# A change to a kernel

A Trainium2 kernel in raw Bass. Each change is traced through the code before it is run; then its result is given, and at the end why.

## The inputs

The reference program's inputs, by name, type and shape:

~~~text
x: float32 [32, 16, 256, 256]
L0_conv_weight: float32 [4, 16, 16, 3, 3]
L0_conv_attn_w1: float32 [4, 16]
L0_conv_attn_b1: float32 [4]
L0_conv_attn_w2: float32 [4, 4]
L0_conv_attn_b2: float32 [4]
L1_conv_weight: float32 [16, 16, 3, 3]
L2_conv_w_real: float32 [16, 16, 3, 3]
L2_conv_w_imag: float32 [16, 16, 3, 3]
L2_conv_b_real: float32 [16]
L2_conv_b_imag: float32 [16]
L3_conv_weight_int8: float32 [16, 16, 3, 3]
L3_conv_scale_weight: float32 [16]
L3_conv_bias: float32 [16]
~~~

## The kernel

This version passes the check below. Parts that the changes do not touch are left out, as marked.

~~~python
from contextlib import ExitStack
import numpy as np
import concourse.bass as bass
from concourse import mybir
T, C, H, W = 32, 16, 256, 256
R = 8
NB = H // R
CB = 4
NQ = NB // CB
PAIRS = NB // 2
PW = W + 2
K0 = 4
NK = W // 2 + 1
G4 = H // 4
FIN = 8
LEVELS = 127.0
AHEAD = 8
XSCALE, WSCALE = 64.0, 16.0
# ... lines 19 to 29 left out
def tables():
# ... lines 31 to 34 left out
    hh, c2, r4 = p // 64, p % 64 // 4, p % 4
    f, cf = p // 16, p % 16
    split = {}
# ... lines 38 to 49 left out
    kinds = np.stack([s == 0, s == 2, side == 0, side == 1], 1).astype(float)
# ... lines 51 to 84 left out
    def add(sel, fo, which, re_re, re_im, im_re, im_im):
# ... lines 86 to 107 left out
def hold(engine, sem, value, gate):
    engine.wait_ge(sem, value)
    engine.sem_inc(gate, 1)
# ... lines 111 to 114 left out
def steps(step, lag, n, ends):
    def body(u, last):
        for k in range(lag, n):
            step(u, k, False, last)
        for k in range(lag):
            step(u if last else u + 1, k + n if last else k, False, last)
        ends(u)
# ... lines 122 to 129 left out
def input_statistics(nc, gate, x, agg):
    COLS = H * W // R
    LOTS = 4
    xv = x.rearrange("t c (g r) w -> t (c g) (r w)", g=R)
    with ExitStack() as ctx:
        xs = ctx.enter_context(nc.sbuf_tensor("st_x", [128, LOTS, COLS // LOTS], F32))
        stats = ctx.enter_context(nc.sbuf_tensor("st_s", [128, 2, PAIRS, 6], F32))
        mv = ctx.enter_context(nc.sbuf_tensor("st_mv", [128, 2, 2], F32))
        loaded = [ctx.enter_context(nc.semaphore(f"st_loaded{i}")) for i in range(LOTS)]
# ... lines 139 to 151 left out
        def _(dve):
            dve.sem_inc(stats_done, PAIRS)
            dve.sem_inc(saved, 2)
            with dve.Fori(0, T // 2) as t2:
                for e in range(2):
                    t = t2 * 2 + e
                    dve.wait_ge(saved, t + 1)
                    for q in range(LOTS):
                        dve.wait_ge(loaded[q], (t + 1) * 16)
                        for j in range(each):
                            nc.vector.bn_stats(stats[:, e, each * q + j, :],
                                               xs[:, q, 512 * j:512 * j + 512]).then_inc(stats_done, 1)
# ... lines 164 to 168 left out
def group_parameters(nc, name, agg, eps, targets):
    n_t = len(targets)
    with ExitStack() as ctx:
        sums = ctx.enter_context(nc.sbuf_tensor(f"{name}_sums", [128, 2, T], F32))
# ... lines 173 to 176 left out
        ps = [ctx.enter_context(nc.psum_tensor(f"{name}_ps{i}", [128, 512], F32)) for i in range(n_t)]
        loaded = ctx.enter_context(nc.semaphore(f"{name}_loaded"))
        averaged = ctx.enter_context(nc.semaphore(f"{name}_averaged"))
        chain = ctx.enter_context(nc.semaphore(f"{name}_chain"))
# ... lines 181 to 183 left out
        def _(sp):
            load_all(sp, loaded, [(gw[:, i, 0:w.shape[1]], w) for i, (w, _, _) in enumerate(targets)])
        @block.vector
        def _(dve):
            nc.vector.memset(epst[:], eps).then_inc(chain, 1)
            nc.vector.tensor_copy(sums[:, 0, :], agg[:, :, 0]).then_inc(chain, 1)
            nc.vector.tensor_tensor(sums[:, 1, :], agg[:, :, 0], agg[:, :, 0], ALU.mult).then_inc(chain, 1)
            dve.wait_ge(chain, 3)
            nc.vector.tensor_tensor(sums[:, 1, :], sums[:, 1, :], agg[:, :, 1], ALU.add).then_inc(chain, 1)
            dve.wait_ge(averaged, n_t)
            for i, (w, n, _) in enumerate(targets):
# ... lines 195 to 197 left out
            for i, (w, n, _) in enumerate(targets):
                nc.vector.tensor_tensor(v[:n, i], m[:n, i, 0], m[:n, i, 0], ALU.mult).then_inc(chain, 1)
            dve.wait_ge(chain, 4 + 2 * n_t)
            for i, (w, n, _) in enumerate(targets):
                nc.vector.tensor_tensor(v[:n, i], m[:n, i, 1], v[:n, i], ALU.subtract).then_inc(chain, 1)
            dve.wait_ge(chain, 4 + 3 * n_t)
            for i, (w, n, _) in enumerate(targets):
                nc.vector.tensor_scalar(v[:n, i], v[:n, i], 0.0, None, ALU.max).then_inc(chain, 1)
            dve.wait_ge(rooted, n_t)
            for i, (w, n, par) in enumerate(targets):
                nc.vector.tensor_copy(par[:n, 0:T, 0], m[:n, i, 0]).then_inc(chain, 1)
                nc.vector.reciprocal(par[:n, 0:T, 1], v[:n, i]).then_inc(chain, 1)
            dve.wait_ge(chain, 4 + 6 * n_t)
            for i, (w, n, par) in enumerate(targets):
                nc.vector.tensor_scalar(par[:n, 0:T, 6], par[:n, 0:T, 1], XSCALE, None, ALU.mult).then_inc(chain, 1)
            dve.wait_ge(chain, 4 + 7 * n_t)
            for i, (w, n, par) in enumerate(targets):
                nc.vector.scalar_tensor_tensor(out=par[:n, 0:T, 7], in0=par[:n, 0:T, 0], scalar=-1.0,
                                               in1=par[:n, 0:T, 6], op0=ALU.mult, op1=ALU.mult).then_inc(chain, 1)
            dve.wait_ge(chain, 4 + 8 * n_t)
        @block.tensor
        def _(pe):
            pe.wait_ge(loaded, 16 * n_t)
            pe.wait_ge(chain, 4)
            for i, (w, n, _) in enumerate(targets):
                nc.tensor.matmul(ps[i][:n, 0:2 * T], gw[:, i, 0:n], sums[:].rearrange("p a t -> p (a t)"),
                                 start=True, stop=True).then_inc(averaged, 1)
        @block.scalar
        def _(act):
            act.wait_ge(chain, 4 + 4 * n_t)
            for i, (w, n, _) in enumerate(targets):
                nc.scalar.activation(v[:n, i], v[:n, i], ACT.Sqrt, bias=epst[:n, 0:1]).then_inc(rooted, 1)
def expert_attention(nc, agg, par, par16, t, w1, b1, w2, b2):
    with ExitStack() as ctx:
# ... lines 232 to 235 left out
        spread, means, pooled, hid, logit = sb("sp", [T, T * K0]), sb("mn", [128, T]), sb("po", [16, T]), \
# ... lines 237 to 240 left out
        ps = [ctx.enter_context(nc.psum_tensor(f"at_ps{i}", [128, 512], F32)) for i in range(4)]
        loaded = ctx.enter_context(nc.semaphore("at_loaded"))
# ... lines 243 to 249 left out
        def _(dve):
            nc.vector.tensor_copy(means[:], agg[:, :, 0]).then_inc(done, 1)
            dve.wait_ge(done, 2)
            nc.vector.tensor_tensor(pooled[:], ps[0][:16, 0:T], par16[:16, 0:T, 0], ALU.subtract).then_inc(done, 1)
            dve.wait_ge(done, 3)
            nc.vector.tensor_tensor(pooled[:], pooled[:], par16[:16, 0:T, 1], ALU.mult).then_inc(done, 1)
            dve.wait_ge(done, 7)
            nc.vector.tensor_tensor(logit[:], ps[2][:T, 0:4], b2r[:], ALU.add).then_inc(done, 1)
# ... lines 258 to 262 left out
            nc.vector.tensor_scalar(prob[:, 0, :], expo[:], inv[:, 0:1], None, ALU.mult).then_inc(done, 1)
            dve.wait_ge(done, 12)
            nc.vector.tensor_tensor(diag[:], spread[:].rearrange("a (t k) -> a t k", k=K0),
                                    prob[:].to_broadcast([T, T, 4]), ALU.mult).then_inc(done, 1)
            nc.vector.memset(ones[:], 1.0).then_inc(done, 1)
            dve.wait_ge(done, 15)
            nc.vector.tensor_copy(par[:, 0:T, 2:6], ps[3][:, 0:T * K0].rearrange("p (t k) -> p t k", k=K0)
# ... lines 270 to 291 left out
def build_weights(nc, name, out, w, kinds, t):
    with ExitStack() as ctx:
        rep = ctx.enter_context(nc.sbuf_tensor(f"{name}_rep", [128, kinds, 3, 3, C, 1], F32))
        hrep = ctx.enter_context(nc.sbuf_tensor(f"{name}_hrep", [128, kinds, C, 1], F32))
# ... lines 296 to 299 left out
        loaded = ctx.enter_context(nc.semaphore(f"{name}_loaded"))
        chain = ctx.enter_context(nc.semaphore(f"{name}_chain"))
# ... lines 302 to 315 left out
        def _(dve):
# ... lines 317 to 320 left out
            for k in range(kinds):
                for s in range(4):
                    if s == 3:
                        nc.vector.tensor_tensor(acc[:, 3], hrep[:, k].to_broadcast(full),
                                                hband[:].to_broadcast(full), ALU.mult).then_inc(chain, 1)
                        chained += 1
                    else:
                        for j in range(3):
                            to = acc[:, s] if j == 0 else tmp[:, j - 1]
                            nc.vector.tensor_tensor(to, rep[:, k, j, s].to_broadcast(full),
                                                    band[:, j].to_broadcast(full), ALU.mult).then_inc(chain, 1)
                        chained += 3
                        dve.wait_ge(chain, chained)
                        nc.vector.tensor_tensor(acc[:, s], acc[:, s], tmp[:, 0], ALU.add).then_inc(chain, 1)
                        chained += 1
                        dve.wait_ge(chain, chained)
                        nc.vector.tensor_tensor(acc[:, s], acc[:, s], tmp[:, 1], ALU.add).then_inc(chain, 1)
# ... lines 338 to 350 left out
def load_halo(dma, hs, x, t, circular, loaded):
    rows = x.rearrange("t c (b r) w -> t c r b w", r=R) if x.shape[1] == C else \
        x.rearrange("t (c r) b w -> t c r b w", r=R)
    for side in range(2):
        row = 0 if side else R - 1
        to, frm = (0, 1) if side else (1, 0)
        for s in range(3):
            p, cols = slice(2 * s + side, 128, R), slice(2 - s, 2 - s + W)
            dma(hs[p, to:to + NB - 1, cols], rows[t, :, row, frm:frm + NB - 1, :]).then_inc(loaded, 16)
            if circular:
                to_, frm_ = (NB - 1, 0) if side else (0, NB - 1)
                dma(hs[p, to_, cols], rows[t, :, row, frm_, :]).then_inc(loaded, 16)
def convolution(nc, gate, name, x, y, base, par, agg, t_, experts, circular, sums=None):
    n_blocks, n_halo = block_loads(x), 12 if circular else 6
    SLOTS, BANKS = 4, 4
# ... lines 366 to 371 stand in the diff
        def sem(n):
            return ctx.enter_context(nc.semaphore(f"{name}_{n}"))
        xs, hs, ys = sb("xs", [128, SLOTS, CB, PW]), sb("hs", [128, 2, NB, PW]), sb("ys", [128, SLOTS, CB, W])
        xf, hf = sb("xf", [128, 2, CB, PW]), sb("hf", [128, 2, CB, PW])
        xh, xl = sb("xh", [128, SLOTS, CB, PW], F16), sb("xl", [128, SLOTS, CB, PW], F16)
        hh, hl = sb("hh", [128, SLOTS, CB, PW], F16), sb("hl", [128, SLOTS, CB, PW], F16)
        wt = sb("wt", [128, 2, 2, 4, 128], F16)
        prod = sb("prod", [128, 4, 512])
        cur = sb("cur", [128, 2, FIN])
        kinds = sb("kinds", [128, 8])
        fill = sb("fill", [128, 2, 4])
        edge = sb("edge", [128, 4, NB, 1])
        stats, mv = sb("stats", [128, 2, PAIRS, 6]), sb("mv", [128, 2, 2])
        rowf = sb("rowf", [128, NB, 48]) if sums is not None else None
        ps = [ctx.enter_context(nc.psum_tensor(f"{name}_ps{i}", [128, 2, W], F32)) for i in range(BANKS)]
        ps_sum = [ctx.enter_context(nc.psum_tensor(f"{name}_psu{i}", [128, 512], F32)) for i in range(2)]
        consts, cleared = sem("consts"), sem("cleared")
        loaded = [sem(f"loaded{i}") for i in range(SLOTS)]
        halo_loaded = [sem(f"halo_loaded{i}") for i in range(2)]
        padded = sem("padded")
        halo_padded = sem("halo_padded")
        chain = sem("chain")
        weights = sem("weights")
        x_norm, h_norm = sem("x_norm"), sem("h_norm")
        x_high, h_high = sem("x_high"), sem("h_high")
        x_low, h_low = sem("x_low"), sem("h_low")
        conv_done = sem("conv_done")
        evac = sem("evac")
        stats_done = sem("stats_done")
        agg_done, saved = sem("agg_done"), sem("saved")
        stored = [sem(f"stored{i}") for i in range(SLOTS)]
        if sums is not None:
            summed = sem("summed")
            sums_out = sem("sums_out")
        block = ctx.enter_context(nc.Block())
        @block.sync
        def _(sp):
            pairs = [(kinds[:], t_["kinds"])]
# ... lines 410 to 416 stand in the diff
                    hold(sp, h_norm, (t - 1) * NQ + TWO, gate)
                    load_halo(sp.dma_start, hs[:, e], x, t, circular, halo_loaded[e])
                    for q in range(NQ):
                        hold(sp, evac, (t * NQ + q - SLOTS) * 2 + 2 + OUT, gate)
# ... lines 421 to 523 stand in the diff
            def row_sums(t, e, i):
                pe.wait_ge(evac, t * PAIRS + i + 1 + OUT)
                slot = i // 2 % SLOTS
                for b in range(2):
                    for half in range(2):
                        last = nc.tensor.matmul(
                            ps_sum[e][:, 48 * half:48 * half + 48],
                            ys[:, slot, 2 * (i % 2) + b, 128 * half:128 * half + 128], rowf[:, 2 * i + b, :],
                            start=(i == 0 and b == 0 and half == 0), stop=(i == PAIRS - 1 and b == 1),
                            skip_group_check=True)
                last.then_inc(summed, 1)
            with pe.Fori(0, T // 2) as t2:
                for e in range(2):
                    t = t2 * 2 + e
                    w_ = wt[:, 0 if circular else e]
                    pe.wait_ge(weights, t + 1)
                    if sums is not None:
                        pe.wait_ge(sums_out, t + 1)
                    for i in range(PAIRS):
                        q, slot, j = i // 2, i // 2 % SLOTS, i % 2
                        if j == 0:
                            pe.wait_ge(x_low, t * NQ + q + 1 + 2)
                            pe.wait_ge(h_low, t * NQ + q + 1 + 2)
                        pe.wait_ge(evac, t * PAIRS + i + 1 + OUT - BANKS)
                        for s in range(4):
                            hi, lo = (xh, xl) if s < 3 else (hh, hl)
# ... lines 550 to 552 left out
                            for n, (w, d) in enumerate(((0, hi), (0, lo), (1, hi))):
                                last = nc.tensor.matmul(ps[i % BANKS][:], w_[:, w, s, :], d,
                                                        start=s == 0 and n == 0, stop=s == 3 and n == 2)
                        last.then_inc(conv_done, 1)
                        if sums is not None and i > 1:
                            row_sums(t, e, i - 2)
                    if sums is not None:
                        row_sums(t, e, PAIRS - 2)
                        row_sums(t, e, PAIRS - 1)
        @block.scalar
        def _(act):
            act.sem_inc(h_norm, TWO)
            if sums is not None:
                act.sem_inc(sums_out, 2)
            for slot in range(SLOTS):
                act.sem_inc(stored[slot], 16)
            def high(u, k):
                e, q, slot, at = k // NQ, k % NQ, k % SLOTS, u * TWO + k
                t = u * 2 + e
                if q == 0:
                    act.wait_ge(halo_padded, t + 2)
                    act.wait_ge(weights, t + 1)
                act.wait_ge(h_low, at + 1)
                nc.scalar.activation(hf[:, k % 2], hs[:, e, CB * q:CB * q + CB], ACT.Identity,
# ... lines 577 to 583 stand in the diff
                slot, at = k % SLOTS, u * TWO + k
                act.wait_ge(evac, at * 2 + 2 + OUT)
                act.dma_start(y[u * 2 + k // NQ, :, CB * (k % NQ):CB * (k % NQ) + CB, :], ys[:, slot]
                              ).then_inc(stored[slot], 16)
            def keep_sums(u, k):
                if sums is not None and k % NQ == NQ - 1:
                    t = u * 2 + k // NQ
                    hold(act, summed, (t + 1) * PAIRS + OUT, gate)
                    nc.scalar.activation(sums[:, t, :], ps_sum[k // NQ][:, 0:96], ACT.Copy).then_inc(sums_out, 1)
            def step(u, k, first, last):
                stage(high, u, k, 0, first, TWO)
                stage(store, u, k, 3, first, TWO)
                stage(keep_sums, u, k, 3, first, TWO)
            body = steps(step, 3, TWO, lambda u: None)
            with act.Fori(0, T // 2 - 1) as u:
                body(u, False)
            body(T // 2 - 1, True)
            for slot in range(SLOTS):
                act.wait_ge(stored[slot], (T * 2 + 1) * 16)
            if sums is not None:
                act.wait_ge(sums_out, T + 2)
        @block.vector
        def _(dve):
            dve.sem_inc(evac, OUT)
            dve.sem_inc(stats_done, OUT)
            dve.sem_inc(saved, 2)
# ... lines 610 to 626 stand in the diff
                if q == 0:
                    dve.wait_ge(saved, t + 1)
                dve.wait_ge(stored[slot], (t * 2 + q // SLOTS + 1) * 16)
                if sums is not None:
                    dve.wait_ge(summed, at * 2 + 2)
                for j in range(2):
                    out = ys[:, slot, 2 * j:2 * j + 2, :]
                    dve.wait_ge(conv_done, at * 2 + j + 1 + FREE)
                    nc.vector.scalar_tensor_tensor(out=out, in0=ps[(2 * k + j) % BANKS][:],
                                                   scalar=1.0 / (XSCALE * WSCALE),
                                                   in1=xs[:, slot, 2 * j:2 * j + 2, 1:1 + W],
                                                   op0=ALU.mult, op1=ALU.add).then_inc(evac, 1)
                for j in range(2):
                    dve.wait_ge(evac, at * 2 + j + 1 + OUT)
                    nc.vector.bn_stats(stats[:, e, 2 * q + j, :], ys[:, slot, 2 * j:2 * j + 2, :]
# ... lines 642 to 647 left out
            def step(u, k, first, last):
# ... lines 649 to 651 left out
            body = steps(step, 2, TWO, lambda u: None)
            with dve.Fori(0, T // 2 - 1) as u:
                body(u, False)
            body(T // 2 - 1, True)
            dve.wait_ge(saved, T + 2)
def frequency_weights(nc, gate, mix, edge, bias_w, uoff, paru, wr, wi, b_re, b_im, t_):
    with ExitStack() as ctx:
# ... lines 659 to 669 left out
        loaded = ctx.enter_context(nc.semaphore("fw_loaded"))
        cleared = ctx.enter_context(nc.semaphore("fw_cleared"))
        chain = ctx.enter_context(nc.semaphore("fw_chain"))
        added = ctx.enter_context(nc.semaphore("fw_added"))
        summed = ctx.enter_context(nc.semaphore("fw_summed"))
        high = ctx.enter_context(nc.semaphore("fw_high"))
        low = ctx.enter_context(nc.semaphore("fw_low"))
# ... lines 677 to 679 left out
        def _(sp):
            for i, src in enumerate((wr, wi)):
                for ri in range(2):
                    for r4 in range(4):
                        sp.dma_start(w[64 * ri + r4:64 * ri + 64:4, i].rearrange("p a b x c y -> p (a b x c y)"),
                                     src).then_inc(loaded, 16)
                for j in range(8):
                    sp.dma_start(wu[16 * j:16 * j + 16, i].rearrange("p a b x c -> p (a b x c)"),
                                 src).then_inc(loaded, 16)
# ... lines 689 to 691 left out
            sp.wait_ge(cleared, 1)
            load_all(sp, loaded, [(bias_w[0:1, 48:64], b_re), (bias_w[1:2, 48:64], b_im)])
        @block.vector
        def _(dve):
            n = 0
            nc.vector.memset(bias_w[:], 0.0).then_inc(cleared, 1)
            dve.wait_ge(loaded, 16 * n_loads)
            for i in range(2):
                nc.vector.tensor_tensor(comb[:, i], w[:, i, 0], w[:, i, 2], ALU.add).then_inc(chain, 1)
                nc.vector.tensor_tensor(comb[:, 2 + i], w[:, i, 0], w[:, i, 2], ALU.subtract).then_inc(chain, 1)
# ... lines 702 to 706 left out
            for m, (re, im) in enumerate(sources):
                for s in range(3):
                    for x_, (src, mask, to) in enumerate(((re, 0, parts), (im, 1, tmp))):
                        nc.vector.tensor_tensor(to[:, m, s].rearrange("p (i o r) -> p i o r", i=2, r=4),
                                                src[:, s].to_broadcast(full), masks[:, mask].to_broadcast(full),
                                                ALU.mult).then_inc(chain, 1)
                        n += 1
            dve.wait_ge(chain, n)
            for m in range(3):
                nc.vector.tensor_tensor(parts[:, m], tmp[:, m], parts[:, m],
                                        ALU.subtract if m == 2 else ALU.add).then_inc(chain, 1)
            n += 3
            dve.wait_ge(chain, n)
            for s in range(3):
                for which in range(4):
                    src = wu[:, which % 2, 2 * (which // 2), s]
                    to = edge[:, s] if which == 0 else tmp[:, s, which - 1]
                    nc.vector.tensor_tensor(to.rearrange("p (a o) -> p a o", a=8),
                                            src.to_broadcast([128, 8, C]), emasks[:, which].to_broadcast([128, 8, C]),
                                            ALU.mult).then_inc(chain, 1)
                n += 4
            for which in range(1, 4):
                dve.wait_ge(chain, n)
                for s in range(3):
                    nc.vector.tensor_tensor(edge[:, s], edge[:, s], tmp[:, s, which - 1], ALU.add).then_inc(chain, 1)
                n += 3
            nc.vector.tensor_tensor(uoff[:], paru[:, 0:T, 0], paru[:, 0:T, 1], ALU.mult).then_inc(chain, 1)
            n += 1
            dve.wait_ge(chain, n)
            nc.vector.tensor_scalar(uoff[:], uoff[:], dc[:, 0:1], None, ALU.mult).then_inc(chain, 1)
            n += 1
            flat = [parts[:, m].rearrange("p s c -> p (s c)") for m in range(3)]
            dve.sem_inc(low, 2)
            with dve.Fori(0, G4 // LOT // 2) as i:
                for e in range(2):
                    lot = i * 2 + e
                    for j in range(LOT):
                        nc.vector.scalar_tensor_tensor(out=partial[:, j], in0=flat[1],
                                                       scalar=phase[:, 0, bass.ds(lot * LOT + j, 1)],
                                                       in1=flat[0], op0=ALU.mult, op1=ALU.add).then_inc(added, 1)
                    hold(dve, added, (lot + 1) * LOT, gate)
                    hold(dve, low, lot + 1, gate)
                    for j in range(LOT):
                        last = nc.vector.scalar_tensor_tensor(out=total[:, e, j], in0=flat[2],
                                                              scalar=phase[:, 1, bass.ds(lot * LOT + j, 1)],
                                                              in1=partial[:, j], op0=ALU.mult, op1=ALU.add)
                    last.then_inc(summed, 1)
# ... lines 754 to 757 left out
        def _(act):
            with act.Fori(0, G4 // LOT // 2) as i:
                for e in range(2):
                    lot = i * 2 + e
                    hold(act, summed, lot + 1, gate)
                    nc.scalar.activation(mix[:, 0, bass.ds(lot * LOT, LOT), :], total[:, e], ACT.Copy
                                         ).then_inc(high, 1)
        @block.gpsimd
        def _(pool):
            with pool.Fori(0, G4 // LOT // 2) as i:
                for e in range(2):
                    lot = i * 2 + e
                    hold(pool, high, lot + 1, gate)
                    nc.gpsimd.tensor_tensor(mix[:, 1, bass.ds(lot * LOT, LOT), :], total[:, e],
                                            mix[:, 0, bass.ds(lot * LOT, LOT), :], ALU.subtract).then_inc(low, 1)
def frequency_layer(nc, gate, x, y, par, paru, uoff, sums, mix, edge, bias_w, agg, high, low, t_):
    xv = x.rearrange("t (c h r) b w -> t h c r (b w)", h=2, r=4)
    yv = y.rearrange("t (c h r) b w -> t h c r (b w)", h=2, r=4)
    SLOTS = 4
    FREE = 2 * SLOTS
    COLS = NK + 1
    with ExitStack() as ctx:
# ... lines 780 to 783 left out
        xs, ys = sb("xs", [128, SLOTS, CB, W]), sb("ys", [128, SLOTS, CB, W])
        adds_h, adds_l = sb("adds_h", [128, NB, 128], F16), sb("adds_l", [64, NB, 128], F16)
# ... lines 786 to 802 left out
        consts, cleared = sem("consts"), sem("cleared")
        loaded = [sem(f"loaded{i}") for i in range(SLOTS)]
        stored = [sem(f"stored{i}") for i in range(SLOTS)]
        normed = sem("normed")
        x_high, x_low = sem("x_high"), sem("x_low")
# ... lines 808 to 821 left out
        def _(sp):
            def flat(v):
                return v.rearrange("p a w -> p (a w)")
            load_all(sp, consts, [(ident16[:], t_["ident16"]), (brow[:], t_["bias_rows"]),
# ... lines 826 to 837 left out
        def _(pe):
# ... lines 839 to 843 left out
            def transpose(t, k):
                pe.wait_ge(x_low, t * PAIRS + k + 1 + 2)
                pe.wait_ge(t_evac, t * PAIRS + k + 1)
                for part in range(2):
                    for b in range(2):
                        for half in range(2):
                            at = 256 * b + 128 * half
                            last = nc.tensor.matmul(ps_t[:, part, at:at + 128],
# ... lines 852 to 854 left out
            def transform(t, k):
                pe.wait_ge(t_evac, t * PAIRS + k + 2)
                pe.wait_ge(z_low, t * PAIRS + k + 1)
                for b in range(2):
                    for half in range(2):
                        for n, (d, w) in enumerate(PASSES):
                            last = nc.tensor.matmul(ps_d[:, 256 * b:256 * b + 256], xt[:, k % 2, d, b, half, :],
# ... lines 862 to 864 left out
            def mixing(t, k):
                pe.wait_ge(z_low, t * PAIRS + k + 2)
                pe.wait_ge(y_low, t * PAIRS + k + 1)
                for b in range(2):
                    bank = ps_m[:, k % 2, 256 * b:256 * b + 256].rearrange("k (i h m) -> k i h m", i=2, h=2)
                    for h in range(2):
# ... lines 871 to 876 left out
                        for s in range(2):
                            for n, (d, w) in enumerate(PASSES):
                                last = nc.tensor.matmul(bank[0:1, 1, h, :], z[:, k % 2, d, b, h, 128 + s:129 + s],
# ... lines 880 to 882 left out
            def inverse(t, k):
# ... lines 884 to 887 left out
                for b in range(2):
# ... lines 889 to 895 left out
                    last = nc.tensor.matmul(to, adds_l[:, 2 * k + b, :], cpq[0:64, bass.ds((t % 2) * W, W)],
                                            start=False, stop=True)
                last.then_inc(i_done, 1)
            def edges(t, part):
                if part == 0:
                    pe.wait_ge(u_in, t + 1)
                    for half in range(2):
                        last = nc.tensor.matmul(ps_c[0:48, 0:W], ut[:, 48 * half:48 * half + 48], dft[:, half, :],
                                                start=half == 0, stop=half == 1)
                    last.then_inc(u_dft, 1)
                elif part == 1:
# ... lines 907 to 910 left out
                    for s in range(2):
                        last = nc.tensor.matmul(ps_c[0:1, 320:384], zu[:, 128 + s:129 + s], edge[:, s, 0:64],
# ... lines 913 to 929 left out
            body = steps(step, 4, PAIRS, lambda t: None)
# ... lines 931 to 934 left out
        def _(act):
# ... lines 936 to 939 left out
            def high(t, k):
# ... lines 941 to 948 left out
            def spectra(t, k):
                act.wait_ge(d_done, t * PAIRS + k + 1 + 2)
                act.wait_ge(m_done, t * PAIRS + k + 1)
                for h in range(2):
                    src = ps_d[64 * h:64 * h + 64, :].rearrange("p (b f) -> p b f", b=2)
                    nc.scalar.activation(z[0:64, k % 2, 0, :, h, 1:1 + NK], src[:, :, 0:NK], ACT.Copy,
                                         scale=ZSCALE / (XSCALE * DSCALE))
                    last = nc.scalar.activation(z[64:128, k % 2, 0, :, h, 2:NK], src[:, :, NK:W], ACT.Copy,
# ... lines 957 to 1008 left out
            body = steps(step, 5, PAIRS, lambda t: None)
# ... lines 1010 to 1023 left out
        def _(dve):
# ... lines 1025 to 1039 left out
            def spectra(t, k):
                dve.wait_ge(z_high, t * PAIRS + k + 1)
                for h in range(2):
                    src = ps_d[64 * h:64 * h + 64, :].rearrange("p (b f) -> p b f", b=2)
                    low_part([z[0:64, k % 2, i, :, h, 1:1 + NK] for i in range(2)], src[:, :, 0:NK],
                             ZSCALE / (XSCALE * DSCALE))
                    last = low_part([z[64:128, k % 2, i, :, h, 2:NK] for i in range(2)], src[:, :, NK:W],
# ... lines 1047 to 1091 left out
            body = steps(step, 4, PAIRS, ends)
# ... lines 1093 to 1095 left out
def quantiser(nc, par, pars, high, low, out_scale, out_bias, wq, wq16, scale_w, bias_w, t_):
    with ExitStack() as ctx:
# ... lines 1098 to 1102 left out
        ps = [ctx.enter_context(nc.psum_tensor(f"qz_ps{i}", [128, 512], F32)) for i in range(2)]
        loaded = ctx.enter_context(nc.semaphore("qz_loaded"))
        chain = ctx.enter_context(nc.semaphore("qz_chain"))
# ... lines 1106 to 1146 left out
def quantised_convolution(nc, gate, x, y, wq, par, out_scale, out_bias, t_):
    yv = y.rearrange("t c (b r) w -> t b c (r w)", r=R)
    SLOTS, BANKS = 4, 4
    FREE = 2 * NQ
    with ExitStack() as ctx:
# ... lines 1152 to 1155 left out
        xs, hs, ys = sb("xs", [128, SLOTS, CB, W]), sb("hs", [128, 2, NB, PW]), sb("ys", [128, SLOTS, CB, W])
        xf, hf = sb("xf", [128, 2, CB, W]), sb("hf", [128, 2, CB, PW])
        xq, hq = sb("xq", [128, 2, CB, PW], BF16), sb("hq", [128, 2, CB, PW], BF16)
        kinds = sb("kinds", [128, 8])
        ps = [ctx.enter_context(nc.psum_tensor(f"qc_ps{i}", [128, 2, W], F32)) for i in range(BANKS)]
        consts, cleared = sem("consts"), sem("cleared")
        loaded = [sem(f"loaded{i}") for i in range(SLOTS)]
        halo_loaded = [sem(f"halo_loaded{i}") for i in range(2)]
# ... lines 1164 to 1166 left out
        chain = sem("chain")
        conv_done = sem("conv_done")
# ... lines 1169 to 1173 left out
        def _(sp):
# ... lines 1175 to 1193 left out
            body = steps(step, 3, FREE, lambda u: None)
# ... lines 1195 to 1242 left out
        def _(dve):
# ... lines 1244 to 1247 left out
            per = 2 * NQ + 2 + NQ
# ... lines 1249 to 1277 left out
        def _(pe):
            pe.sem_inc(conv_done, 4)
            with pe.Fori(0, T) as t:
                for q in range(NQ):
                    pe.wait_ge(quant, t * NQ + q + 1)
                    for j in range(2):
                        pe.wait_ge(evac, (t * NQ + q) * 2 + j + 1)
                        for s in range(4):
                            rhs = xq[:, q % 2, 2 * j:2 * j + 2, s:s + W] if s < 3 else \
                                hq[:, q % 2, 2 * j:2 * j + 2, 1:1 + W]
                            last = nc.tensor.matmul(ps[(2 * q + j) % BANKS][:], wq[:, 0, s, :], rhs,
                                                    start=s == 0, stop=s == 3)
                        last.then_inc(conv_done, 1)
def network(nc, a, t, out):
# ... lines 1292 to 1295 left out
    with ExitStack() as ctx:
# ... lines 1297 to 1299 left out
        par, pars, paru = sb("par", [128, T + 1, FIN]), sb("pars", [128, T + 1, FIN]), sb("paru", [128, T + 1, FIN])
        par16 = sb("par16", [16, T + 1, FIN])
        sums = sb("sums", [128, T, 96])
        high, low = sb("high", [128, T]), sb("low", [128, T])
        out_scale, out_bias = sb("out_scale", [128, 1]), sb("out_bias", [128, 1])
        cleared = ctx.enter_context(nc.semaphore("par_cleared"))
        gate = ctx.enter_context(nc.semaphore("gate"))
# ... lines 1307 to 1315 left out
        with nc.sbuf_tensor("base0", [128, K0, 4, 128], F32) as base:
# ... lines 1317 to 1319 left out
        with nc.sbuf_tensor("base1", [128, 1, 4, 128], F32) as base:
# ... lines 1321 to 1323 left out
        with nc.sbuf_tensor("mix", [128, 2, G4, 3 * 128], F16) as mix, \
                nc.sbuf_tensor("edge", [128, 3, 128], F32) as edge, \
                nc.sbuf_tensor("bias_w", [2, 64], F32) as bias_w, nc.sbuf_tensor("uoff", [128, T], F32) as uoff:
# ... lines 1327 to 1329 left out
        with nc.sbuf_tensor("base3", [128, 1, 4, 128], F32) as base, \
                nc.sbuf_tensor("base3h", [128, 1, 4, 128], BF16) as base16:
# ... lines 1332 to 1364 left out
~~~

## The check

Each version is built for the chip and then run in the instruction-level simulator with its race detector on. The run must end, and the outputs must be finite and agree with the reference within bounds. A version can fail by a data race, a semaphore race, a deadlock, NaN or inf, wrong values, a read of memory that it has not written, or a refusal by the build. The simulator fills memory that was never written with NaN and refuses most reads of bytes that still belong to an earlier tile.

## Change 1, to the kernel above

~~~diff
--- before.py
+++ after.py
@@ -366,6 +366,7 @@
     FREE = 2 * PAIRS
     OUT = 2 * SLOTS
     TWO = 2 * NQ
+    cols = slice(0, PW) if circular else slice(1, 1 + W)
     with ExitStack() as ctx:
         def sb(n, shape, dt=F32):
             return ctx.enter_context(nc.sbuf_tensor(f"{name}_{n}", shape, dt))
@@ -410,7 +411,7 @@
             if sums is not None:
                 pairs.append((rowf[:].rearrange("p b f -> p (b f)"), t_["row_sums"]))
             load_all(sp, consts, pairs)
-            sp.wait_ge(cleared, 2)
+            sp.wait_ge(cleared, 3)
             with sp.Fori(0, T // 2) as t2:
                 for e in range(2):
                     t = t2 * 2 + e
@@ -421,103 +422,125 @@
                         load_blocks(sp.dma_start, xs[:, q % SLOTS, :, 1:1 + W], x, t, q, loaded[q % SLOTS])
         @block.gpsimd
         def _(pool):
-            nc.gpsimd.memset(xs[:], 0.0).then_inc(cleared, 1)
-            nc.gpsimd.memset(hs[:], 0.0).then_inc(cleared, 1)
             pool.sem_inc(padded, 1)
             pool.sem_inc(halo_padded, 1)
             pool.sem_inc(h_low, 2)
+            nc.gpsimd.memset(hs[:], 0.0).then_inc(cleared, 1)
+            for buf in (xh, xl):
+                nc.gpsimd.memset(buf[:, :, :, 0:PW:PW - 1], 0.0).then_inc(cleared, 1)
             hold(pool, consts, 16 * (2 if sums is not None else 1), gate)
-            kb, kh, kc = (1, 5, 1) if circular else (12, 3, 0)
-            per = kb + kh + NQ * kc
-            def split(src, e, at):
-                nc.gpsimd.tensor_scalar(prod[:, 1], src, WSCALE, None, ALU.mult).then_inc(chain, 1)
+            hold(pool, cleared, 3, gate)
+            starts = (0, 1, 5, 6) if circular else (0, 1, 6, 8, 9, 10, 11, 12, 14, 15)
+            before = 3 if circular else 0
+            def split(src, e, r, at):
+                high = wt[:, e, 0].rearrange("p s m -> p (s m)")
+                if r == 0:
+                    nc.gpsimd.tensor_scalar(prod[:, 1], src, WSCALE, None, ALU.mult).then_inc(chain, 1)
+                elif r == 1:
+                    nc.gpsimd.tensor_copy(high, prod[:, 1]).then_inc(chain, 1)
+                else:
+                    nc.gpsimd.tensor_tensor(wt[:, e, 1].rearrange("p s m -> p (s m)"), prod[:, 1], high,
+                                            ALU.subtract).then_inc(chain, 1)
                 hold(pool, chain, at + 1, gate)
-                high = wt[:, e, 0].rearrange("p s m -> p (s m)")
-                nc.gpsimd.tensor_copy(high, prod[:, 1]).then_inc(chain, 1)
-                hold(pool, chain, at + 2, gate)
-                return nc.gpsimd.tensor_tensor(wt[:, e, 1].rearrange("p s m -> p (s m)"), prod[:, 1], high,
-                                               ALU.subtract)
-            def parameters(t, e, at):
-                copied = nc.gpsimd.tensor_copy(cur[:, e, :], par[:, t, :])
-                copied.then_inc(chain, 1)
-                hold(pool, chain, at + 1, gate)
-                if circular:
-                    pool.sem_inc(weights, 1)
-                    return at + 1
-                for k in range(experts):
-                    nc.gpsimd.tensor_scalar(prod[:, k], base[:, k].rearrange("p s m -> p (s m)"),
-                                            cur[:, e, 2 + k:3 + k], None, ALU.mult).then_inc(chain, 1)
-                nc.gpsimd.tensor_scalar(fill[:, e, :], kinds[:, 0:4], cur[:, e, 0:1], None,
-                                        ALU.mult).then_inc(chain, 1)
-                hold(pool, chain, at + 6, gate)
-                for k in (0, 2):
-                    nc.gpsimd.tensor_tensor(prod[:, k], prod[:, k], prod[:, k + 1], ALU.add).then_inc(chain, 1)
-                hold(pool, chain, at + 8, gate)
-                nc.gpsimd.tensor_tensor(prod[:, 0], prod[:, 0], prod[:, 2], ALU.add).then_inc(chain, 1)
-                hold(pool, chain, at + 9, gate)
-                split(prod[:, 0], e, at + 9).then_inc(chain, 1)
-                hold(pool, chain, at + 12, gate)
-                pool.sem_inc(weights, 1)
-                return at + 12
-            before = 0
+            def halo_circular(t, e, r, at):
+                h_ = hs[:, e]
+                if r == 0:
+                    hold(pool, halo_padded, t + 1, gate)
+                    for i, col in enumerate((PW - 1, 0, 1, W)):
+                        kind = (0, 1, 4, 5)[i]
+                        nc.gpsimd.tensor_scalar(edge[:, i], h_[:, :, col:col + 1], kinds[:, kind:kind + 1],
+                                                None, ALU.mult).then_inc(chain, 1)
+                else:
+                    hold(pool, chain, at, gate)
+                    nc.gpsimd.tensor_tensor(h_[:, :, 1:2], edge[:, 0], edge[:, 2], ALU.add).then_inc(chain, 1)
+                    hold(pool, chain, at + 1, gate)
+                    nc.gpsimd.tensor_tensor(h_[:, :, W:W + 1], edge[:, 1], edge[:, 3], ALU.add
+                                            ).then_inc(halo_padded, 1)
+            def halo_zero(e, r, at):
+                h_ = hs[:, e]
+                if r == 0:
+                    for i, b in enumerate((0, NB - 1)):
+                        nc.gpsimd.tensor_scalar(h_[:, b, :], h_[:, b, :], kinds[:, 6 + i:7 + i],
+                                                fill[:, e, 2 + i:3 + i], ALU.mult, ALU.add).then_inc(chain, 1)
+                else:
+                    hold(pool, chain, at, gate)
+                    nc.gpsimd.tensor_scalar(h_[:, :, 1:2], h_[:, :, 1:2], kinds[:, 4:5], fill[:, e, 0:1],
+                                            ALU.mult, ALU.add).then_inc(chain, 1)
+                    hold(pool, chain, at + 1, gate)
+                    nc.gpsimd.tensor_scalar(h_[:, :, W:W + 1], h_[:, :, W:W + 1], kinds[:, 5:6],
+                                            fill[:, e, 1:2], ALU.mult, ALU.add).then_inc(halo_padded, 1)
+            def prepare(t, t2, e, r):
+                at = t * starts[-1] + starts[r] + before
+                halo_round = r - (1 if circular else 7)
+                if halo_round == 0:
+                    hold(pool, halo_loaded[e], (t2 + 1) * 16 * n_halo, gate)
+                if r == 0:
+                    nc.gpsimd.tensor_copy(cur[:, e, :], par[:, t, :]).then_inc(chain, 1)
+                    hold(pool, chain, at + 1, gate)
+                    if circular:
+                        pool.sem_inc(weights, 1)
+                elif circular:
+                    halo_circular(t, e, halo_round, at)
+                elif halo_round >= 0:
+                    halo_zero(e, halo_round, at)
+                elif r == 1:
+                    for k in range(experts):
+                        nc.gpsimd.tensor_scalar(prod[:, k], base[:, k].rearrange("p s m -> p (s m)"),
+                                                cur[:, e, 2 + k:3 + k], None, ALU.mult).then_inc(chain, 1)
+                    nc.gpsimd.tensor_scalar(fill[:, e, :], kinds[:, 0:4], cur[:, e, 0:1], None,
+                                            ALU.mult).then_inc(chain, 1)
+                elif r == 2:
+                    hold(pool, chain, at, gate)
+                    for k in (0, 2):
+                        nc.gpsimd.tensor_tensor(prod[:, k], prod[:, k], prod[:, k + 1], ALU.add).then_inc(chain, 1)
+                elif r == 3:
+                    hold(pool, chain, at, gate)
+                    nc.gpsimd.tensor_tensor(prod[:, 0], prod[:, 0], prod[:, 2], ALU.add).then_inc(chain, 1)
+                    hold(pool, chain, at + 1, gate)
+                else:
+                    split(prod[:, 0], e, r - 4, at)
+                    if r == 6:
+                        pool.sem_inc(weights, 1)
+            places = ((3, 0), (6, 0), (6, 1)) if circular else \
+                ((3, 0), (3, 1), (4, 0), (4, 1), (5, 0), (5, 1), (6, 0), (6, 1), (7, 0))
             if circular:
-                split(base[:, 0].rearrange("p s m -> p (s m)"), 0, 0).then_inc(chain, 1)
-                before = 3
-                hold(pool, chain, before, gate)
-            parameters(0, 0, before)
-            with pool.Fori(0, T // 2) as t2:
+                for r in range(3):
+                    split(base[:, 0].rearrange("p s m -> p (s m)"), 0, r, r)
+            for r in range(len(places)):
+                prepare(0, 0, 0, r)
+            def pad(t, q):
+                slot = q % SLOTS
+                hold(pool, loaded[slot], (t * 2 + q // SLOTS + 1) * 16 * n_blocks, gate)
+                hold(pool, padded, 2 * (t * NQ + q) + 1, gate)
+                x_ = xs[:, slot]
+                nc.gpsimd.tensor_copy(x_[:, :, 0:1], x_[:, :, W:W + 1]).then_inc(padded, 1)
+                hold(pool, padded, 2 * (t * NQ + q) + 2, gate)
+                nc.gpsimd.tensor_copy(x_[:, :, PW - 1:PW], x_[:, :, 1:2]).then_inc(padded, 1)
+            def body(t2, last):
                 for e in range(2):
                     t = t2 * 2 + e
-                    at = t * per + kb + before
-                    hold(pool, halo_loaded[e], (t2 + 1) * 16 * n_halo, gate)
-                    h_ = hs[:, e]
-                    if circular:
-                        hold(pool, halo_padded, t + 1, gate)
-                        for i, col in enumerate((PW - 1, 0, 1, W)):
-                            kind = (0, 1, 4, 5)[i]
-                            nc.gpsimd.tensor_scalar(edge[:, i], h_[:, :, col:col + 1], kinds[:, kind:kind + 1],
-                                                    None, ALU.mult).then_inc(chain, 1)
-                        at = at + 4
-                        hold(pool, chain, at, gate)
-                        nc.gpsimd.tensor_tensor(h_[:, :, 1:2], edge[:, 0], edge[:, 2], ALU.add).then_inc(chain, 1)
-                        at = at + 1
-                        hold(pool, chain, at, gate)
-                        nc.gpsimd.tensor_tensor(h_[:, :, W:W + 1], edge[:, 1], edge[:, 3], ALU.add
-                                                ).then_inc(halo_padded, 1)
-                    else:
-                        for i, b in enumerate((0, NB - 1)):
-                            nc.gpsimd.tensor_scalar(h_[:, b, :], h_[:, b, :], kinds[:, 6 + i:7 + i],
-                                                    fill[:, e, 2 + i:3 + i], ALU.mult, ALU.add).then_inc(chain, 1)
-                        at = at + 2
-                        hold(pool, chain, at, gate)
-                        nc.gpsimd.tensor_scalar(h_[:, :, 1:2], h_[:, :, 1:2], kinds[:, 4:5], fill[:, e, 0:1],
-                                                ALU.mult, ALU.add).then_inc(chain, 1)
-                        at = at + 1
-                        hold(pool, chain, at, gate)
-                        nc.gpsimd.tensor_scalar(h_[:, :, W:W + 1], h_[:, :, W:W + 1], kinds[:, 5:6],
-                                                fill[:, e, 1:2], ALU.mult, ALU.add).then_inc(halo_padded, 1)
                     for q in range(NQ):
-                        slot = q % SLOTS
-                        if q == NQ // 2:
-                            hold(pool, conv_done, t * PAIRS + FREE, gate)
-                            at = parameters(t + 1, 1 - e, at)
-                        hold(pool, loaded[slot], (t * 2 + q // SLOTS + 1) * 16 * n_blocks, gate)
-                        hold(pool, padded, t * NQ + q + 1, gate)
-                        x_ = xs[:, slot]
-                        if circular:
-                            nc.gpsimd.tensor_copy(x_[:, :, 0:1], x_[:, :, W:W + 1]).then_inc(chain, 1)
-                            at = at + 1
-                            hold(pool, chain, at, gate)
-                            nc.gpsimd.tensor_copy(x_[:, :, PW - 1:PW], x_[:, :, 1:2]).then_inc(padded, 1)
-                        else:
-                            nc.gpsimd.tensor_scalar(x_[:, :, 0:PW:PW - 1], x_[:, :, 0:PW:PW - 1], 0.0,
-                                                    cur[:, e, 0:1], ALU.mult, ALU.add).then_inc(padded, 1)
-                        hold(pool, h_high, t * NQ + q + 1, gate)
-                        nc.gpsimd.tensor_tensor(hl[:, slot], hf[:, q % 2], hh[:, slot], ALU.subtract
-                                                ).then_inc(h_low, 1)
+                        for place in range(2):
+                            for r, p_ in enumerate(places):
+                                if p_ == (q, place) and not (last and e == 1):
+                                    if r == 0:
+                                        hold(pool, conv_done, t * PAIRS + FREE, gate)
+                                    prepare(t + 1, t2 + e, 1 - e, r)
+                            if place == 0:
+                                if circular and not (last and e == 1 and q == NQ - 1):
+                                    pad(t + (q + 1) // NQ, (q + 1) % NQ)
+                                hold(pool, h_high, t * NQ + q + 1, gate)
+                                nc.gpsimd.tensor_tensor(hl[:, q % SLOTS], hf[:, q % 2], hh[:, q % SLOTS],
+                                                        ALU.subtract).then_inc(h_low, 1)
+            if circular:
+                pad(0, 0)
+            with pool.Fori(0, T // 2 - 1) as t2:
+                body(t2, False)
+            body(T // 2 - 1, True)
         @block.tensor
         def _(pe):
             pe.sem_inc(conv_done, FREE)
+            pe.wait_ge(cleared, 3)
             if sums is not None:
                 pe.sem_inc(summed, OUT)
                 pe.wait_ge(consts, 32)
@@ -577,7 +600,7 @@
                                      scale=cur[:, e, 6:7], bias=cur[:, e, 7:8]).then_inc(h_norm, 1)
                 act.wait_ge(conv_done, (at - SLOTS) * 2 + 2 + FREE)
                 act.wait_ge(x_norm, at + 1)
-                nc.scalar.activation(xh[:, slot], xf[:, k % 2], ACT.Copy).then_inc(x_high, 1)
+                nc.scalar.activation(xh[:, slot, :, cols], xf[:, k % 2, :, cols], ACT.Copy).then_inc(x_high, 1)
                 act.wait_ge(h_norm, at + 1 + TWO)
                 nc.scalar.activation(hh[:, slot], hf[:, k % 2], ACT.Copy).then_inc(h_high, 1)
             def store(u, k):
@@ -610,17 +633,21 @@
             dve.sem_inc(x_low, 2)
             def normalise(u, k):
                 e, q, slot, at = k // NQ, k % NQ, k % SLOTS, u * TWO + k
+                t = u * 2 + e
                 if q == 0:
-                    dve.wait_ge(weights, u * 2 + e + 1)
-                dve.wait_ge(padded, at + 2)
+                    dve.wait_ge(weights, t + 1)
+                if circular:
+                    dve.wait_ge(padded, 2 * at + 3)
+                else:
+                    dve.wait_ge(loaded[slot], (t * 2 + q // SLOTS + 1) * 16 * n_blocks)
                 dve.wait_ge(x_low, at + 1)
-                nc.vector.tensor_scalar(xf[:, k % 2], xs[:, slot], cur[:, e, 0:1], cur[:, e, 6:7],
+                nc.vector.tensor_scalar(xf[:, k % 2, :, cols], xs[:, slot, :, cols], cur[:, e, 0:1], cur[:, e, 6:7],
                                         ALU.subtract, ALU.mult).then_inc(x_norm, 1)
             def low(u, k):
                 at = u * TWO + k
                 dve.wait_ge(x_high, at + 1)
-                nc.vector.tensor_tensor(xl[:, k % SLOTS], xf[:, k % 2], xh[:, k % SLOTS], ALU.subtract
-                                        ).then_inc(x_low, 1)
+                nc.vector.tensor_tensor(xl[:, k % SLOTS, :, cols], xf[:, k % 2, :, cols], xh[:, k % SLOTS, :, cols],
+                                        ALU.subtract).then_inc(x_low, 1)
             def results(u, k):
                 e, q, slot, at = k // NQ, k % NQ, k % SLOTS, u * TWO + k
                 t = u * 2 + e
~~~

### Trace

1. Hunks in order.
- New `cols`: the full 258 columns if circular, else 1..256.
- SP: `cleared` threshold 2 becomes 3.
- GPSIMD: the `xs` memset goes, and pad-column memsets of `xh` and `xl` come. `parameters` and the halo code become `prepare` rounds on `chain`, placed between `h_low` blocks. `pad` runs only when circular, one block ahead, counting `padded` by two. The last trip is peeled.
- PE: new `pe.wait_ge(cleared, 3)`.
- ACT: `xh` write narrowed to `cols`.
- DVE: `normalise` and `low` narrowed to `cols`; `normalise` waits on `padded` at 2*at+3, or on `loaded[slot]`.

2. Constants: NB=32, NQ=8, PAIRS=16, TWO=16, FREE=32, OUT=8, PW=258.

3. `cleared`: one increment from `hs`, two from `for buf in (xh, xl)`, so 3. The waits on SP, GPSIMD and PE all ask for the full total, so no subset of increments can satisfy them. The halo DMAs into `hs` follow the memset through `sp.wait_ge(cleared, 3)`.

4. Is any unwritten byte of `xs` or `xf` read when not circular? Columns 0 and 257 of `xs` now have no writer. `normalise` reads `xs[:, slot, :, cols]`, which is 1..256; `results` reads `1:1 + W`. `xf` is written in `cols` and read by `high` and `low` in `cols`. The taps on `xh` and `xl` need columns 0..257; 0 and 257 come from the memset `buf[:, :, :, 0:PW:PW - 1]` over all four slots, and nothing later touches them. The old pad held `cur[:, e, 0:1]`, which the normalisation turned into (m - m)*scale = 0, so zero is the same value. No NaN enters here.

5. Circular: `cols` is everything, so columns 0 and 257 of `xs` must be written first. `pad` copies column 256 to 0 and column 1 to 257 after `loaded[slot]`. `padded` starts at 1; block n waits for 2n+1, goes to 2n+2, waits, then reaches 2n+3. DVE waits `2 * at + 3` with at = n. Block 0 gives 3, block 9 gives 21, block 255 gives 513. The peel omits the pad after t=31, q=7, and `pad(0, 0)` precedes the loop, so there are 256 pads. The counts match.

6. Does the memset of `xh`/`xl` race with ACT and DVE writes? When circular they write the same bytes. GPSIMD does `hold(pool, cleared, 3, gate)` before any `weights` or `pad`; DVE waits `weights` at q == 0, and ACT waits `weights, t + 1`. Both are ordered behind the memset, in the other mode too. PE has its own wait.

7. DVE without `padded`: does `loaded[slot]` alone suffice? For t=0, q=0 it asks 16*n_blocks; q=4 asks 32*n_blocks; t=31, q=7 asks 64*16*n_blocks. SP refills a slot only after `hold(sp, evac, (t * NQ + q - SLOTS) * 2 + 2 + OUT, gate)`, so two fills of one slot never share the semaphore in flight, which is the hazard the Trainium skill's page "DMA: Bandwidth & Descriptors" warns of. The refill also follows both `normalise` and `results` on the old contents.

8. `chain` when not circular, experts 4: r0 adds 1, r1 adds 4+1, r2 adds 2, r3 adds 1, r4 to r6 one each, r7 two, r8 one. Running starts are 0, 1, 6, 8, 9, 10, 11, 12, 14, 15, exactly `starts`. Holds: r2 at 6, r3 at 8 then 9, splits at 10, 11, 12, `halo_zero` at 14 then 15. At t=1 r0 begins at 15 and holds 16. The final halo write goes to `halo_padded`, outside this count. Circular: `split` takes 1, 2, 3, then 1, 4, 1 per tile; `starts` (0, 1, 5, 6) plus `before` 3 agrees. Only GPSIMD increments `chain`.

9. GPSIMD dependencies across rounds. The skill's "GPSIMD Engine Reference" says consecutive Pool instructions are no barrier between cores. `prod[:, 1]` is overwritten by split r4 after r3's `hold(pool, chain, at, gate)` at 8 covered its last reader. `wt[:, e, 1]` reads `high` after 11. `fill` is read in r7 after r2's hold at 6 covered it. The next tile's `prod` products follow the hold at 12. Circular `edge` is rewritten only after `hold(pool, halo_padded, t + 1, gate)`, which covers the last read. `fill[:, e]` two tiles on: its last reader signals `halo_padded`, which ACT awaits before work that reaches `conv_done`; r0 then holds `conv_done`. Ordered.

10. Early rewriting of `cur[:, 1 - e]` and `wt[:, 1 - e]`: r0 at (3,0) holds `conv_done, t * PAIRS + FREE`, hence all matmuls of tile t-1, and with them its `normalise` and `high` reads. At t=0 the hold is 32, met by PE's initial increment.

11. Arguments of `prepare(t + 1, t2 + e, 1 - e, r)`: e=0 gives the same t2 and half 1; e=1 gives t2+1 and half 0. The halo threshold `(t2 + 1) * 16 * n_halo` fits. Prepared tiles are 0 plus 1..31, since `not (last and e == 1)` skips 32. `halo_padded` for tile t ends at t+2, which is what `high` awaits.

12. Deadlock: earlier GPSIMD waits are the main danger. Circular at t, q=6, place 0 holds `halo_loaded` for t+1. SP must pass the load of (t,7), needing evac of block 3, and `h_norm` of tiles up to t-1. `results` lags `normalise` by two through `steps(step, 2, TWO, ...)`, so block 3 follows `normalise` 5; pads up to 6 and `h_low` 0..5 are already issued. `high(5)` asks h_low ≥ at+1, meaning block 3. Progress holds.

13. `pad(n+1)` before `h_low(n)`: the load of n+1 needs evac n-3, at DVE step n-1, needing pad n-1 and `x_high(n-2)`, which needs `h_low` n-4. All are earlier in GPSIMD order. At q=7, `pad(t+1, 0)` needs evac of (t,4), again n-3. Non-circular (6,1) and (7,0) have `h_low` to 6 behind them; `high(t,7)` needs nothing from r8. The order inside the DVE step is left out, but the printed lag suffices.

14. Correction to step 13: `high` also waits `conv_done` for at-4 and `x_norm` at; with n = 7 those are block 3 and a `normalise` whose pad is issued already. No cycle appears.

15. `hs` reuse: SP's `h_norm` hold covers ACT's reads two tiles back. `halo_zero` on tile t+1 touches the other half from the one ACT reads for t.

16. Legality: the memset is f16 with partition plus three dims, four in all, in SBUF. The f16 writes from column 1 start at 2-byte multiples, which the SBUF page's element rule allows. No new space is taken.

17. Weighing: counts, orders and values close. The riskiest new access is PE's read of `xh`/`xl` pad columns, closed by `pe.wait_ge(cleared, 3)` after the memset over all slots. Next is the DVE read of `xs` on `loaded[slot]` alone, closed by SP's `evac` hold. The remaining risk lies in left-out lines of the DVE step and stages. The forecast is a pass.

Verdict before the run: it passes the check (chance of passing: 88 in 100).

### Result

The version passed the check.

## Why change 1 passed

A near version deadlocked:

~~~text
DeadlockException: Deadlock detected!
simulate(): machine quiescent with 5 timeline(s) still parked — deadlock:
  Core 0: PL waits for an instruction of its own.
  The program has branches, so an instruction said to be still to come may never run.
  Core 0: PL is stuck at I-3718 (EventSemaphore, just before kernel.py:448): c1_halo_padded (Sem159) is 0 and must be >= 1. PL I-3728 (TensorTensor, kernel.py:454) would add 1, but comes 8 instructions after this wait, on the same engine; 4 more instructions would add to it.
[cut]
~~~

From that version to this one:

~~~diff
--- before.py
+++ after.py
@@ -423,4 +423,7 @@
         @block.gpsimd
         def _(pool):
+            pool.sem_inc(padded, 1)
+            pool.sem_inc(halo_padded, 1)
+            pool.sem_inc(h_low, 2)
             nc.gpsimd.memset(hs[:], 0.0).then_inc(cleared, 1)
             for buf in (xh, xl):
@@ -530,7 +533,4 @@
                                 nc.gpsimd.tensor_tensor(hl[:, q % SLOTS], hf[:, q % 2], hh[:, q % SLOTS],
                                                         ALU.subtract).then_inc(h_low, 1)
-            pool.sem_inc(padded, 1)
-            pool.sem_inc(halo_padded, 1)
-            pool.sem_inc(h_low, 2)
             if circular:
                 pad(0, 0)
~~~

The easiest place to break is the prologue. `for r in range(len(places))` with `prepare(0, 0, 0, r)` now runs the halo work of tile 0 before any loop. In circular mode r=1 reaches `hold(pool, halo_padded, t + 1, gate)`, so GPSIMD waits for `halo_padded` to be at least 1. The first real increment, on the write of column W in `halo_circular`, comes after that wait on the same queue. Only the seed can satisfy it. `pool.sem_inc(halo_padded, 1)` stands at the head of the GPSIMD program here, so the wait is met.

The near version put the three seeds after the prologue, just before `pad(0, 0)`. Its message fits: `c1_halo_padded` is 0 and must be at least 1, and the TensorTensor that would add 1 lies behind the wait. `halo_zero` has no wait on `halo_padded`, so the convolution that the prefix `c1` names must be a circular one.

The rule comes from the code and the message: an engine cannot pass a wait whose only remaining increments it issues later itself. The other handoffs hold too: two `padded` steps per block, `chain` totals of 6 and 15 per tile, and pad columns of `xh` and `xl` cleared before `cleared` reaches 3. The simulator run settles nothing about the chip.

The trace in hindsight. The forecast was right. The counts in steps 5 and 8 and the written-bytes argument in steps 4 to 6 carried it. Step 5 set the seed of `padded` at 1 and step 9 cited the circular hold on `halo_padded`, but no step ran the prologue's wait on `halo_padded`, whose seed is among the three lines the near version misplaced. The deadlock search in steps 12 to 14 began inside the loop. Steps 12 to 14 rested on the left-out body of the DVE step, as steps 13 and 17 admit; the passing run settles that doubt for the simulator.

To carry over. When a change moves a loop's first round into a prologue, check that every semaphore seed that its waits need and that the same engine issues is issued before that prologue, in each mode of the kernel.
